# A change to a kernel

A Trainium2 kernel in raw Bass. Each change is traced through the code before it is run; then its result is given, and at the end why.

## The inputs

The reference program's inputs, by name, type and shape:

~~~text
L0_attn_x: float32 [2, 2048, 128]
L0_attn_Wdt: float32 [128, 128]
L0_attn_bdt: float32 [128]
L0_attn_WB: float32 [16, 128]
L0_attn_WC: float32 [16, 128]
L0_attn_A_log: float32 [128, 16]
L0_attn_Dp: float32 [128]
L0_ffn_router_w: float32 [64, 128]
L0_ffn_correction_bias: float32 [64]
L0_ffn_up_w: float32 [64, 128, 64]
L0_ffn_down_w: float32 [64, 64, 128]
L0_ffn_shared_up_w: float32 [128, 256]
L0_ffn_shared_down_w: float32 [256, 128]
~~~

## The kernel

This version passes the check below. Parts that the changes do not touch are left out, as marked.

~~~python
from contextlib import ExitStack
import numpy as np
import concourse.bass as bass
from concourse import mybir
F32 = mybir.dt.float32
F32R = mybir.dt.float32r
BF16 = mybir.dt.bfloat16
I32 = mybir.dt.int32
ALU = mybir.AluOpType
ACT = mybir.ActivationFunctionType
AX = mybir.AxisListType
P = 128
LOG1P = [0.999999970540657, -0.49999501516787703, 0.33319271342517287, -0.24844369892616386,
         0.19111431081225275, -0.13674769707020493, 0.07836166803754308, -0.029588507405152252,
         0.005253457800249444]
NORM_LIMIT = 20.0
SAFE_SQUARE = NORM_LIMIT * NORM_LIMIT * 0.99
DT_MID, DT_HALF = (0.1 + 0.001) / 2, (0.1 - 0.001) / 2
def layer_program(nc, x_in, wdt_in, bdt_in, wb_in, wc_in, alog_in, dp_in, rw_in, cbias_in,
                  up_in, down_in, sup_in, sdown_in, out):
    BATCH, SEQ, D = x_in.shape
    N = wb_in.shape[0]
    E, _, I = up_in.shape
    SH = sup_in.shape[1]
    T = BATCH * SEQ
    CT = 512
    NCH = T // CT
    CPB = SEQ // CT
    KB = CT // P
    PAIRS = E // 2
    SHP = SH // P
    SLOTS = PAIRS + SHP
    QUARTERS = 4
    G, TOPG = 8, 4
    EG = E // G
    x_flat = x_in.rearrange("b l d -> (b l) d")
    out_flat = out.rearrange("b l d -> (b l) d")
    def x_chunk(c):
        return x_flat[bass.ds(c * CT, CT), :].rearrange("(k p) d -> p k d", p=P)
    def out_chunk(c):
        return out_flat[bass.ds(c * CT, CT), :].rearrange("(k p) d -> p k d", p=P)
    def col(v):
        return v.rearrange("(p a) -> p a", a=1)
    with ExitStack() as ctx:
        def sb(name, shape, dt=F32):
            return ctx.enter_context(nc.sbuf_tensor(name, shape, dt))
        def sem(name):
            return ctx.enter_context(nc.semaphore(name))
        up_hi, up_lo = sb("up_hi", [P, E * I], F32R), sb("up_lo", [P, E * I], F32R)
# ... lines 50 to 52 left out
        proj_hi, proj_lo = sb("proj_hi", [P, 3, P], F32R), sb("proj_lo", [P, 3, P], F32R)
        onehot_e = sb("onehot_e", [P, E, I], F32R)
        onehot_bc = sb("onehot_bc", [P, 2 * N], F32R)
        ident = sb("ident", [P, P])
        a16 = sb("a16", [P, N])
        dtbias, dtmid = sb("dtbias", [P, 1]), sb("dtmid", [P, 1])
        bdt, dp = sb("bdt", [P, 1]), sb("dp", [P, 1])
        keep = sb("keep", [P, NCH])
        cbias = sb("cbias", [P, E])
        halves = sb("halves", [P, KB])
        dt_all, dtx_all, rest = sb("dt_all", [P, T]), sb("dtx_all", [P, T]), sb("rest", [P, T])
# ... lines 64 to 70 left out
        zt, wexp, poly, zpos = sb("zt", [P, CT]), sb("wexp", [P, CT]), sb("poly", [P, CT]), sb("zpos", [P, CT])
# ... lines 72 to 86 left out
        prod, yacc = sb("prod", [P, 2, CT]), sb("yacc", [P, CT])
        ot, xr, res = sb("ot", [P, CT]), sb("xr", [P, KB, D]), sb("res", [P, KB, D])
        gmax = sb("gmax", [P, NCH])
        gm1, gmt, flag = sb("gm1", [P, 1]), sb("gmt", [1, 1]), sb("flag", [1, 1], I32)
        colb = sb("colb", [P, 2, P], F32R)
        ones = relu[:, 0, 0:P]
        bcs, hs, da = (relu[:, 1, o:o + 2 * w].rearrange("p (b n) -> p b n", b=2)
                       for o, w in ((0, 2 * N), (128, N), (192, N)))
        junk, ss, nrm, scl = sb("junk", [P, 2, N]), sb("ss", [P, 2]), sb("nrm", [P, 2]), sb("scl", [P, 2])
        up_raw = rest
        small = dt_all[:, 0:3 * P].rearrange("p (a k) -> p a k", a=3)
        sup_raw = dt_all[:, 3 * P:3 * P + SH]
        alog = dt_all[:, 1024:1024 + N]
        th = dt_all[:, 1088:1088 + N]
        ea = dt_all[:, 1152:1152 + N]
        ident_r = dtx_all[:, 0:P]
        oh64 = dtx_all[:, P:P + E]
        smallt = dtx_all[:, 512:512 + 3 * P]
        def bank(name):
            return ctx.enter_context(nc.psum_tensor(name, [P, CT], F32))
        U = [bank("U0"), bank("U1")]
        CB = bank("CB")
        DN = bank("DN")
        BB, BCC = bank("BB"), bank("BCC")
        GR = bank("GR")
        M = bank("M")
        w_small, w_late, w_sdown = sem("w_small"), sem("w_late"), sem("w_sdown")
        w_up = [sem(f"w_up{q}") for q in range(QUARTERS)]
        w_down = [sem(f"w_down{q}") for q in range(QUARTERS)]
        const_ready, pool_init = sem("const_ready"), sem("pool_init")
        wt_ready, proj_ready, up_high, up_split, act_init, dve_init = (
            sem("wt_ready"), sem("proj_ready"), sem("up_high"), sem("up_split"), sem("act_init"), sem("dve_init"))
# ... lines 119 to 122 left out
        z_done, z_copied, sp_ready, th_ready, dt_ready, dtx_ready = (
            sem("z_done"), sem("z_copied"), sem("sp_ready"), sem("th_ready"),
            sem("dt_ready"), sem("dtx_ready"))
        bc_done, bchi_ready, bclo_ready = sem("bc_done"), sem("bchi_ready"), sem("bclo_ready")
        lg_done, lg_copied, lgt_done, sig_exp = sem("lg_done"), sem("lg_copied"), sem("lgt_done"), sem("sig_exp")
        poly_added, poly_scaled = sem("poly_added"), sem("poly_scaled")
        sig_one, sig_ready, sfc_ready = sem("sig_one"), sem("sig_ready"), sem("sfc_ready")
        cc_ready, ct_done, chi_ready, clo_ready = sem("cc_ready"), sem("ct_done"), sem("chi_ready"), sem("clo_ready")
        up_done, relu_done, sq_done, cb_done, mul_done, down_done = (
            sem("up_done"), sem("relu_done"), sem("sq_done"), sem("cb_done"), sem("mul_done"), sem("down_done"))
        tanh_done, exp_done, bb_done, bcc_done, db_done, scan_done = (
            sem("tanh_done"), sem("exp_done"), sem("bb_done"), sem("bcc_done"), sem("db_done"), sem("scan_done"))
        ym_done, yacc_done, carry_done, gram_done = (
            sem("ym_done"), sem("yacc_done"), sem("carry_done"), sem("gram_done"))
        dn_copied = sem("dn_copied")
        ot_ready, ot_done, res_ready, diag_done, gmax_done = (
            sem("ot_ready"), sem("ot_done"), sem("res_ready"), sem("diag_done"), sem("gmax_done"))
        g_end, flag_ready = sem("g_end"), sem("flag_ready")
        ot_begun = sem("ot_begun")
        passed = sem("passed")
        s_step_dve = sem("s_step_dve")
        s_col, s_bc, s_exp, s_ss, s_norm, s_sqrt, s_ot, s_otd, s_res, s_store, s_xr = (
            sem("s_col"), sem("s_bc"), sem("s_exp"), sem("s_ss"), sem("s_norm"),
            sem("s_sqrt"), sem("s_ot"), sem("s_otd"), sem("s_res"), sem("s_store"), sem("s_xr"))
        def wait(eng, s, value):
            if not isinstance(value, int) or value > 0:
                eng.wait_ge(s, value)
        def alone(eng):
            eng.sem_inc(passed, 1)
        def act_at(slot):
            return zt[:, :] if slot == SLOTS - 1 else act[:, slot % 3, :]
        def sl(c):
            return bass.ds(c * CT, CT)
        def par(c):
            return bass.ds((c % 2) * CT, CT)
        STEPS = len(LOG1P) - 1
        DVE_PREP = 22
        POOL_PREP = 2
        class Chain:
            def __init__(self, eng, s, base):
                self.eng, self.s, self.base, self.n = eng, s, base, 0
            def then(self, ins):
                ins.then_inc(self.s, 1)
                self.n += 1
            def wait(self, by_itself=False):
                wait(self.eng, self.s, self.base + self.n)
                if by_itself:
                    alone(self.eng)
        block = ctx.enter_context(nc.Block())
        @block.sync
        def _(sp):
            sp.dma_start(xs[:, :, :], x_chunk(0)).then_inc(x_loaded, 16)
            for r in range(P // (2 * N)):
                sp.dma_start(small[2 * N * r:2 * N * r + N, 1, :], wb_in).then_inc(w_small, 16)
                sp.dma_start(small[2 * N * r + N:2 * N * (r + 1), 1, :], wc_in).then_inc(w_small, 16)
            sp.dma_start(small[:, 0, :], wdt_in).then_inc(w_small, 16)
            for r in range(P // E):
                sp.dma_start(small[E * r:E * (r + 1), 2, :], rw_in).then_inc(w_small, 16)
            sp.dma_start(alog, alog_in).then_inc(w_late, 16)
            sp.dma_start(bdt[:, :], col(bdt_in)).then_inc(w_late, 16)
            sp.dma_start(dp[:, :], col(dp_in)).then_inc(w_late, 16)
            sp.dma_start(cbias[:, :], cbias_in.rearrange("(a e) -> a e", a=1).broadcast_to([P, E])).then_inc(w_late, 16)
            sp.dma_start(sup_raw, sup_in).then_inc(w_late, 16)
            for q in range(QUARTERS):
                e0, e1 = q * E // QUARTERS, (q + 1) * E // QUARTERS
                sp.dma_start(up_raw[:, e0 * I:e1 * I].rearrange("p (e i) -> p e i", i=I),
                             up_in[e0:e1].rearrange("e h i -> h e i")).then_inc(w_up[q], 16)
                sp.dma_start(down[:, e0 // 2:e1 // 2, :],
                             down_in[e0:e1].rearrange("(j e) i h -> (e i) j h", e=2)).then_inc(w_down[q], 16)
            sp.dma_start(sdown[:, :, :], sdown_in.rearrange("(j p) h -> p j h", p=P)).then_inc(w_sdown, 16)
            def transfers(c, first, last):
                if not first:
                    sp.dma_start(xr[:, :, :], x_chunk(c - 1)).then_inc(xr_loaded, 16)
                if not last:
                    wait(sp, xn_ready, c + 1)
                    alone(sp)
                    sp.dma_start(xs[:, :, :], x_chunk(c + 1)).then_inc(x_loaded, 16)
                if not first:
                    wait(sp, res_ready, c)
                    alone(sp)
                    sp.dma_start(out_chunk(c - 1), res[:, :, :]).then_inc(stored, 16)
                    sp.wait_ge(stored, 16 * c)
                    alone(sp)
            transfers(0, True, False)
            with sp.Fori(1, NCH - 1) as c:
                transfers(c, False, False)
            transfers(NCH - 1, False, True)
            transfers(NCH, False, True)
            sp.wait_ge(flag_ready, 1)
            safe = sp.value_load(flag[0:1, 0:1])
            with sp.If(safe == 0):
                with sp.Fori(0, NCH) as c:
                    sp.dma_start(xr[:, :, :], x_chunk(c)).then_inc(s_xr, 16)
                    sp.wait_ge(s_res, c + 1)
                    alone(sp)
                    sp.dma_start(out_chunk(c), res[:, :, :]).then_inc(s_store, 16)
                    sp.wait_ge(s_store, 16 * (c + 1))
                    alone(sp)
        @block.gpsimd
        def _(pool):
            g = nc.gpsimd
            n_init = [0]
            def init(ins):
                ins.then_inc(pool_init, 1)
                n_init[0] += 1
                pool.wait_ge(pool_init, n_init[0])
# ... lines 229 to 240 left out
            g.memset(gmt[:, :], 0.0).then_inc(const_ready, 1)
            def prep(pc, slot):
                chain = chains["p"]
                if slot == 1:
                    pool.wait_ge(var_ready, pc + 1)
                    alone(pool)
                    chain.then(g.tensor_scalar(vare[:, :], mv[:, :, 1], 1e-5, None, ALU.add))
                    chain.wait(True)
                    g.tensor_tensor(rstd[:, :], vare[:, :], halves[:, :], ALU.pow).then_inc(rstd_ready, 1)
                if slot == 7:
                    pool.wait_ge(xlo_ready, pc + 1)
                    pool.wait_ge(xhi_ready, pc + 1)
                    alone(pool)
                    chain.then(g.tensor_tensor(xt[:, :], x_hi[:, par(pc)].bitcast(F32),
                                               x_lo[:, par(pc)].bitcast(F32), ALU.add))
                k, odd = divmod(slot - 11, 2)
                if 0 <= k < STEPS and not odd:
                    pool.wait_ge(poly_added, pc * STEPS + k + 1)
                    g.tensor_tensor(poly[:, :], poly[:, :], wexp[:, :], ALU.mult).then_inc(poly_scaled, 1)
                if slot == 11 + 2 * STEPS:
                    pool.wait_ge(poly_scaled, (pc + 1) * STEPS)
                    g.tensor_tensor(poly[:, :], poly[:, :], zpos[:, :], ALU.add).then_inc(sp_ready, 1)
                if slot == 17:
                    pool.wait_ge(sig_ready, pc + 1)
                    alone(pool)
                    g.tensor_tensor(sfc[:, :, :], sig[:, :, :], cbias[:, :].unsqueeze(1).broadcast_to([P, KB, E]),
                                    ALU.add).then_inc(sfc_ready, 1)
                if slot == 30:
                    pool.wait_ge(dt_ready, pc + 1)
                    alone(pool)
                    if isinstance(pc, int) and pc == 0:
                        pool.wait_ge(up_split, 1)
                    g.tensor_tensor(rest[:, sl(pc)], xt[:, :], dp[:, 0:1].broadcast_to([P, CT]), ALU.mult)
                    g.tensor_tensor(dtx_all[:, sl(pc)], dt_all[:, sl(pc)], xt[:, :], ALU.mult).then_inc(dtx_ready, 1)
            def split_up(q):
                cols = slice(q * E * I // QUARTERS, (q + 1) * E * I // QUARTERS)
                pool.wait_ge(up_high, q + 1)
                g.tensor_tensor(up_lo[:, cols], up_raw[:, cols], up_hi[:, cols].bitcast(F32),
                                ALU.subtract).then_inc(up_split, 1)
            def out_begin(c):
                wait(pool, yacc_done, (c + 1) * (N - 1))
                alone(pool)
                g.tensor_tensor(ot[:, :], rest[:, sl(c)], yacc[:, :], ALU.add).then_inc(ot_begun, 1)
            def out_end(c):
                pool.wait_ge(dn_copied, c + 1)
                pool.wait_ge(ot_begun, c + 1)
                alone(pool)
                g.tensor_tensor(rest[:, sl(c)], rest[:, sl(c)], zt[:, :], ALU.add)
                g.tensor_tensor(ot[:, :], ot[:, :], zt[:, :], ALU.add).then_inc(ot_ready, 1)
            def main(c, slot):
                if slot % 2 == 0 and 2 <= slot <= 2 * N:
                    n = slot // 2 - 1
                    pool.wait_ge(scan_done, c * N + n + 1)
                    alone(pool)
                    nxt = NCH - 1 if isinstance(c, int) and c == NCH - 1 else c + 1
                    g.tensor_tensor(carry[:, n:n + 1], h[:, n % 2, CT - 1:CT], keep[:, bass.ds(nxt, 1)],
                                    ALU.mult).then_inc(carry_done, 1)
                    if n:
                        pool.wait_ge(ym_done, c * N + n + 1)
                        wait(pool, yacc_done, c * (N - 1) + n - 1)
                        g.tensor_tensor(yacc[:, :], yacc[:, :], prod[:, n % 2, :], ALU.add).then_inc(yacc_done, 1)
            chains = {}
            def chunk(c, first, last):
                if not last:
                    chains["p"] = Chain(pool, pool_prep, (c + 1) * POOL_PREP)
                for slot in range(SLOTS):
                    if slot == 0 and not first:
                        out_begin(c - 1)
                    if first and slot in (2, 6, 10):
                        split_up(1 + (slot - 2) // 4)
                    if slot == 3 and not first:
                        out_end(c - 1)
                    main(c, slot)
                    if not last:
                        prep(c + 1, slot)
                assert last or chains["p"].n == POOL_PREP, chains["p"].n
            chains["p"] = Chain(pool, pool_prep, 0)
            for slot in range(SLOTS):
                if slot == 28:
                    split_up(0)
                if slot == 17:
                    pool.wait_ge(w_late, 5 * 16)
                prep(0, slot)
            chunk(0, True, False)
            with pool.Fori(1, NCH - 1) as c:
                chunk(c, False, False)
            chunk(NCH - 1, False, True)
            out_begin(NCH - 1)
            out_end(NCH - 1)
        @block.scalar
        def _(act_e):
            a = nc.scalar
            def late():
              act_e.wait_ge(w_late, 5 * 16)
              a.activation(th, alog, ACT.Tanh, scale=0.1).then_inc(act_init, 1)
              act_e.wait_ge(act_init, 1)
              a.activation(ea, th, ACT.Exp, scale=10.0).then_inc(act_init, 1)
              a.activation(sup_hi[:, :], sup_raw, ACT.Copy).then_inc(act_init, 1)
            act_e.wait_ge(wt_ready, 3)
            a.activation(proj_hi[:, :, :].rearrange("p a k -> p (a k)"), M[:, 0:3 * P], ACT.Copy).then_inc(proj_ready, 1)
            def prep(pc, slot):
                if slot == 6:
                    act_e.wait_ge(xt_done, pc + 1)
                    alone(act_e)
                    a.activation(x_hi[:, par(pc)], M[:, :], ACT.Copy).then_inc(xhi_ready, 1)
                if slot == 11:
                    act_e.wait_ge(lg_done, pc + 1)
                    a.activation(logit[:, :], M[:, :], ACT.Copy).then_inc(lg_copied, 1)
                if slot == 13:
                    act_e.wait_ge(lgt_done, pc + 1)
                    a.activation(sig[:, :, :].rearrange("p k e -> p (k e)"), M[:, 0:KB * E], ACT.Exp,
                                 scale=-1.0).then_inc(sig_exp, 1)
                    act_e.wait_ge(sig_exp, pc + 1)
                    alone(act_e)
                    a.activation(sig[:, :, :], sig[:, :, :], ACT.Copy, bias=1.0).then_inc(sig_one, 1)
                if slot == 9:
                    act_e.wait_ge(z_done, pc + 1)
                    wait(act_e, sp_ready, pc)
                    if not isinstance(pc, int) or pc > 1:
                        act_e.wait_ge(ot_ready, pc - 1)
                    a.activation(zt[:, :], M[:, :], ACT.Identity, bias=bdt[:, 0:1]).then_inc(z_copied, 1)
                    act_e.wait_ge(z_copied, pc + 1)
                    a.activation(wexp[:, :], zt[:, :], ACT.Abs).then_inc(act_prep, 1)
                if slot == 10:
                    a.activation(zpos[:, :], zt[:, :], ACT.Relu)
                    act_e.wait_ge(act_prep, 2 * pc + 1)
                    a.activation(wexp[:, :], wexp[:, :], ACT.Exp, scale=-1.0).then_inc(act_prep, 1)
                    act_e.wait_ge(act_prep, 2 * pc + 2)
                    alone(act_e)
                    if not isinstance(pc, int) or pc > 1:
                        act_e.wait_ge(gmax_done, pc - 1)
                    a.activation(poly[:, :], wexp[:, :], ACT.Copy, scale=LOG1P[-1], bias=LOG1P[-2]).then_inc(poly_added, 1)
                k, odd = divmod(slot - 12, 2)
                if 0 <= k < STEPS - 1 and not odd:
                    act_e.wait_ge(poly_scaled, pc * STEPS + k + 1)
                    a.activation(poly[:, :], poly[:, :], ACT.Copy, bias=LOG1P[STEPS - 2 - k]).then_inc(poly_added, 1)
                if slot == 16:
                    act_e.wait_ge(bc_done, pc + 1)
                    alone(act_e)
                    a.activation(bc_all[:, sl(pc)], M[:, :], ACT.Copy).then_inc(bchi_ready, 1)
                if slot == 28:
                    act_e.wait_ge(sp_ready, pc + 1)
                    a.activation(zt[:, :], poly[:, :], ACT.Tanh, scale=0.5 / DT_HALF,
                                 bias=dtbias[:, 0:1]).then_inc(th_ready, 1)
                if slot == 29:
                    act_e.wait_ge(th_ready, pc + 1)
                    alone(act_e)
                    a.activation(dt_all[:, sl(pc)], zt[:, :], ACT.Identity, scale=2.0 * DT_HALF,
                                 bias=dtmid[:, 0:1]).then_inc(dt_ready, 1)
                if slot == 32:
                    act_e.wait_ge(ct_done, pc + 1)
                    alone(act_e)
                    a.activation(comb[:, par(pc)], M[:, :], ACT.Copy).then_inc(chi_ready, 1)
            def main(c, slot):
                s = c * SLOTS + slot
                n = slot // 2
                act_e.wait_ge(up_done, s + 1)
                wait(act_e, sq_done, s - 1)
                a.activation(relu[:, slot % 2, :], U[slot % 2][:, :], ACT.Relu).then_inc(relu_done, 1)
                if n < N and slot % 2 == 0:
                    wait(act_e, scan_done, c * N + n - 1)
                    alone(act_e)
                    a.activation(decay[:, n % 2, :], dt_all[:, sl(c)], ACT.Tanh, scale=a16[:, n:n + 1]).then_inc(tanh_done, 1)
                if n < N and slot % 2 == 1:
                    act_e.wait_ge(tanh_done, c * N + n + 1)
                    a.activation(decay[:, n % 2, :], decay[:, n % 2, :], ACT.Exp, scale=16.0).then_inc(exp_done, 1)
                act_e.wait_ge(relu_done, s + 1)
                if slot < PAIRS:
                    wait(act_e, mul_done, c * PAIRS + slot - 1)
                    dst = sq[:, slot % 2, :]
                else:
                    act_e.wait_ge(down_done, s - 2)
                    if slot == SLOTS - 1:
                        act_e.wait_ge(dt_ready, c + 1)
                    dst = act_at(slot)
                a.activation(dst, relu[:, slot % 2, :], ACT.Square).then_inc(sq_done, 1)
            def dn_copy(c):
                act_e.wait_ge(down_done, (c + 1) * SLOTS)
                a.activation(zt[:, :], DN[:, :], ACT.Copy).then_inc(dn_copied, 1)
            def split_up(q):
                cols = slice(q * E * I // QUARTERS, (q + 1) * E * I // QUARTERS)
                act_e.wait_ge(w_up[q], 16)
                a.activation(up_hi[:, cols], up_raw[:, cols], ACT.Copy).then_inc(up_high, 1)
            def chunk(c, first, last):
                for slot in range(SLOTS):
                    if slot == 3 and not first:
                        dn_copy(c - 1)
                    if slot == 0:
                        act_e.wait_ge(dt_ready, c + 1)
                    main(c, slot)
                    if not last:
                        prep(c + 1, slot)
            for slot in range(SLOTS):
                if slot == 7:
                    late()
                if slot in (14, 18, 22, 26):
                    split_up((slot - 14) // 4)
                if slot == 28:
                    act_e.wait_ge(dve_init, 4)
                prep(0, slot)
            chunk(0, True, False)
            with act_e.Fori(1, NCH - 1) as c:
                chunk(c, False, False)
            chunk(NCH - 1, False, True)
            dn_copy(NCH - 1)
            act_e.wait_ge(flag_ready, 1)
            safe = act_e.value_load(flag[0:1, 0:1])
            with act_e.If(safe == 0):
                with act_e.Fori(0, SEQ) as t:
                    for b in range(2):
                        i = a.activation(da[:, b, :], a16[:, :], ACT.Tanh, scale=dt_all[:, bass.ds(t + b * SEQ, 1)])
                    i.then_inc(s_exp, 1)
                    act_e.wait_ge(s_exp, 2 * t + 1)
                    a.activation(da[:, :, :], da[:, :, :], ACT.Exp, scale=16.0).then_inc(s_exp, 1)
                    act_e.wait_ge(s_norm, t + 1)
                    a.activation(nrm[:, :], M[:, 64:66], ACT.Sqrt).then_inc(s_sqrt, 1)
        @block.vector
        def _(dve):
            v = nc.vector
            v.memset(dtbias[:, :], -0.5 * DT_MID / DT_HALF).then_inc(dve_init, 1)
            v.memset(dtmid[:, :], DT_MID).then_inc(dve_init, 1)
            dve.wait_ge(const_ready, 1)
            v.tensor_copy(onehot_bc[:, :], oh64[:, 0:2 * N])
            def constants(slot):
                if slot == 2:
                    dve.wait_ge(proj_ready, 1)
                    v.tensor_tensor(proj_lo[:, :, :].rearrange("p a k -> p (a k)"), M[:, 0:3 * P],
                                    proj_hi[:, :, :].rearrange("p a k -> p (a k)").bitcast(F32),
                                    ALU.subtract).then_inc(proj_ready, 1)
                if slot == 8:
                    dve.wait_ge(act_init, 3)
                    v.tensor_scalar(a16[:, :], ea, -1.0 / 16, None, ALU.mult).then_inc(dve_init, 1)
                    v.tensor_tensor(sup_lo[:, :], sup_raw, sup_hi[:, :].bitcast(F32), ALU.subtract)
                if slot == 14:
                    v.tensor_copy(onehot_e[:, :, :], oh64.unsqueeze(2).broadcast_to([P, E, I])).then_inc(dve_init, 1)
            def dup(t, n):
                return t.unsqueeze(2).broadcast_to([P, KB * G, n])
            RECIP_AT = {14: [0], 15: [1, 2], 16: [3]}
            def prep(pc, slot):
                ch = chains["v"]
                def op(f, *args, **kw):
                    ch.wait(f in (v.max, v.match_replace))
                    ch.then(f(*args, **kw))
                if slot == -0.5:
# ... lines 485 to 487 left out
                    ch.then(i)
                    ch.wait(True)
                    for k in range(KB):
                        i = v.bn_aggr(mv[:, k, :], stats[:, k, :])
# ... lines 492 to 499 left out
                if slot == 7:
                    dve.wait_ge(xhi_ready, pc + 1)
                    v.tensor_tensor(x_lo[:, par(pc)], M[:, :], x_hi[:, par(pc)].bitcast(F32),
                                    ALU.subtract).then_inc(xlo_ready, 1)
                if slot == 17:
                    dve.wait_ge(bchi_ready, pc + 1)
                    v.tensor_tensor(bc_all[E:P, sl(pc)], M[E:P, :], bc_all[E:P, sl(pc)].bitcast(F32),
                                    ALU.subtract).then_inc(bclo_ready, 1)
                for k in RECIP_AT.get(slot, []):
                    if k == 0:
# ... lines 510 to 533 left out
                if slot == 21:
                    ch.wait(True)
                    for k in range(KB):
                        i = v.max(gtop[:, k, :], g1a[:, k * G:(k + 1) * G])
# ... lines 538 to 540 left out
                if slot == 22:
                    ch.wait(True)
                    for k in range(KB):
                        groups = slice(k * G, (k + 1) * G)
# ... lines 545 to 554 left out
                if slot in (24, 25):
                    ch.wait(True)
                    for k in range(KB // 2) if slot == 24 else range(KB // 2, KB):
                        i = v.max(top8[:, k, :], masked[:, k, :])
                    ch.then(i)
                if slot in (25.5, 26.5):
                    ch.wait(True)
                    for k in range(KB // 2) if slot == 25.5 else range(KB // 2, KB):
                        i = v.match_replace(out=picked[:, k, :], in_to_replace=top8[:, k, :],
# ... lines 564 to 582 left out
                if slot == 33:
                    dve.wait_ge(chi_ready, pc + 1)
                    v.tensor_tensor(comb[E:P, par(pc)], M[E:P, :], comb[E:P, par(pc)].bitcast(F32),
                                    ALU.subtract).then_inc(clo_ready, 1)
            def mul(c, slot):
                s = c * SLOTS + slot
                m = c * PAIRS + slot
                dve.wait_ge(sq_done, s + 1)
                dve.wait_ge(cb_done, m + 1)
                wait(dve, down_done, s - 2)
                v.tensor_tensor(act_at(slot), sq[:, slot % 2, :], CB[:, :], ALU.mult).then_inc(mul_done, 1)
            def ymul(c, n):
                dve.wait_ge(scan_done, c * N + n + 1)
                dve.wait_ge(bcc_done, c * N + n + 1)
                if n == 0:
                    wait(dve, ot_begun, c)
                    dst = yacc[:, :]
                else:
                    wait(dve, yacc_done, c * (N - 1) + n - 2)
                    dst = prod[:, n % 2, :]
                v.tensor_tensor(dst, h[:, n % 2, :], BCC[:, :], ALU.mult).then_inc(ym_done, 1)
            diag = poly[:, :].rearrange("p (k t) -> p k t", k=KB)
            def norms(c, part):
                if part == 0:
                    dve.wait_ge(gram_done, (c + 1) * N)
                    v.tensor_tensor(diag, GR[:, :].rearrange("p (k t) -> p k t", k=KB),
                                    ident[:, :].unsqueeze(1).broadcast_to([P, KB, P]), ALU.mult).then_inc(diag_done, 1)
                else:
                    dve.wait_ge(diag_done, c + 1)
                    v.tensor_reduce(gmax[:, bass.ds(c, 1)], diag, axis=AX.XY, op=ALU.max).then_inc(gmax_done, 1)
            def result(c):
                dve.wait_ge(ot_done, c + 1)
                dve.wait_ge(xr_loaded, 16 * (c + 1))
                v.tensor_tensor(res[:, :, :], M[:, :].rearrange("p (k d) -> p k d", k=KB), xr[:, :, :],
                                ALU.add).then_inc(res_ready, 1)
            chains = {}
            def chunk(c, first, last):
                if not last:
                    chains["v"] = Chain(dve, dve_prep, (c + 1) * DVE_PREP)
                for slot in range(SLOTS):
                    n = slot // 2
                    if slot == 0:
                        dve.wait_ge(dtx_ready, c + 1)
                    if 1 <= slot <= PAIRS:
                        mul(c, slot - 1)
                    if slot % 2 == 0 and 1 <= n <= N:
                        ymul(c, n - 1)
                    if slot == 0 and not first:
                        norms(c - 1, 0)
                    if not last:
                        prep(c + 1, slot - 0.5)
                    if slot == 5 and not first:
                        result(c - 1)
                    if slot % 2 == 0 and n < N:
                        dve.wait_ge(bb_done, c * N + n + 1)
                        wait(dve, scan_done, c * N + n)
                        v.tensor_tensor(db[:, :], dtx_all[:, sl(c)], BB[:, :], ALU.mult).then_inc(db_done, 1)
                    if slot == 9 and not first:
                        norms(c - 1, 1)
                    if slot % 2 == 1 and n < N:
                        dve.wait_ge(db_done, c * N + n + 1)
                        dve.wait_ge(exp_done, c * N + n + 1)
                        wait(dve, gram_done, c * N + n - 1)
                        wait(dve, carry_done, c * N + max(n - 1, 0))
                        initial = 0.0 if first else carry[:, n:n + 1]
                        v.tensor_tensor_scan(h[:, n % 2, :], decay[:, n % 2, :], db[:, :], initial,
                                             ALU.mult, ALU.add).then_inc(scan_done, 1)
                    if not last:
                        prep(c + 1, slot)
                assert last or chains["v"].n == DVE_PREP, chains["v"].n
            chains["v"] = Chain(dve, dve_prep, 0)
            for slot in range(SLOTS):
                prep(0, slot - 0.5)
                constants(slot)
                prep(0, slot)
            chunk(0, True, False)
            with dve.Fori(1, NCH - 1) as c:
                chunk(c, False, False)
            chunk(NCH - 1, False, True)
            norms(NCH - 1, 0)
            norms(NCH - 1, 1)
            result(NCH - 1)
            dve.wait_ge(gmax_done, NCH)
            v.tensor_reduce(gm1[:, :], gmax[:, :], axis=AX.X, op=ALU.max).then_inc(g_end, 1)
            dve.wait_ge(g_end, 2)
            v.tensor_reduce(gmt[:, :], GR[0:1, 0:P], axis=AX.X, op=ALU.max).then_inc(g_end, 1)
            dve.wait_ge(g_end, 3)
            v.tensor_scalar(flag[:, :], gmt[:, :], SAFE_SQUARE, None, ALU.is_lt).then_inc(flag_ready, 1)
            dve.wait_ge(flag_ready, 1)
            safe = dve.value_load(flag[0:1, 0:1])
            with dve.If(safe == 0):
                v.memset(ones[:, :], 1.0)
                v.memset(hs[:, :, :], 0.0).then_inc(s_step_dve, 1)
                STEP = 11
                with dve.Fori(0, SEQ) as t:
                    cnt = [0]
                    def link(ins):
                        ins.then_inc(s_step_dve, 1)
                        cnt[0] += 1
                    def linked():
                        dve.wait_ge(s_step_dve, t * STEP + cnt[0] + 1)
# ... lines 684 to 717 left out
                with dve.Fori(0, NCH) as c:
                    v.tensor_tensor(ot[:, :], rest[:, sl(c)], dt_all[:, sl(c)], ALU.add).then_inc(s_ot, 1)
                    dve.wait_ge(s_otd, c + 1)
                    dve.wait_ge(s_xr, 16 * (c + 1))
                    v.tensor_tensor(res[:, :, :], M[:, :].rearrange("p (k d) -> p k d", k=KB), xr[:, :, :],
                                    ALU.add).then_inc(s_res, 1)
        @block.tensor
        def _(pe):
            mm = nc.tensor.matmul
            def three(dst, hi, lo, cols, start=True, stop=True):
                mm(dst, hi, x_hi[:, cols], start=start, stop=False)
                mm(dst, hi, x_lo[:, cols], start=False, stop=False)
                return mm(dst, lo, x_hi[:, cols], start=False, stop=stop)
            def transposes(src):
                for k in range(KB):
                    i = nc.tensor.transpose(M[:, k * P:(k + 1) * P], src(k), ident[:, :])
                return i
            pe.wait_ge(const_ready, 1)
            pe.wait_ge(w_small, 16 * (2 * (P // (2 * N)) + 1 + P // E))
            for k in range(3):
                nc.tensor.transpose(M[:, k * P:(k + 1) * P], small[:, k, :], ident[:, :]).then_inc(wt_ready, 1)
            def prep(pc, slot):
                if slot == 6:
                    pe.wait_ge(xn_ready, pc + 1)
                    if not isinstance(pc, int) or pc > 1:
                        pe.wait_ge(res_ready, pc - 1)
                    transposes(lambda k: xn[:, k, :]).then_inc(xt_done, 1)
                if slot == 8:
                    pe.wait_ge(xlo_ready, pc + 1)
                    three(M[:, :], proj_hi[:, 0, :], proj_lo[:, 0, :], par(pc)).then_inc(z_done, 1)
                if slot == 10:
                    pe.wait_ge(z_copied, pc + 1)
                    three(M[:, :], proj_hi[:, 2, :], proj_lo[:, 2, :], par(pc)).then_inc(lg_done, 1)
                if slot == 12:
                    pe.wait_ge(lg_copied, pc + 1)
                    alone(pe)
                    for k in range(KB):
                        i = nc.tensor.transpose(M[:, k * E:(k + 1) * E], logit[0:E, k * P:(k + 1) * P], ident[0:E, 0:E])
                    i.then_inc(lgt_done, 1)
                if slot == 15:
                    pe.wait_ge(sig_exp, pc + 1)
                    three(M[:, :], proj_hi[:, 1, :], proj_lo[:, 1, :], par(pc)).then_inc(bc_done, 1)
                if slot == 32:
                    pe.wait_ge(cc_ready, pc + 1)
                    transposes(lambda k: cc[:, k, :, :].rearrange("p r e -> p (r e)")).then_inc(ct_done, 1)
            def down_mm(c, slot):
                s = c * SLOTS + slot
                if slot < PAIRS:
                    pe.wait_ge(mul_done, c * PAIRS + slot + 1)
                    w, a = down[:, slot, :], act_at(slot)
                else:
                    pe.wait_ge(sq_done, s + 1)
                    w, a = sdown[:, slot - PAIRS, :], act_at(slot)
                mm(DN[:, :], w, a, start=slot == 0, stop=slot == SLOTS - 1).then_inc(down_done, 1)
            def cb_mm(c, slot):
                wait(pe, mul_done, c * PAIRS + slot)
                mm(CB[:, :], onehot_e[:, 2 * slot:2 * slot + 2, :].rearrange("p e i -> p (e i)"),
                   comb[:, par(c)], start=True, stop=True).then_inc(cb_done, 1)
            def gram(c, n):
                pe.wait_ge(scan_done, c * N + n + 1)
                if n == 0:
                    wait(pe, diag_done, c)
                pe.wait_ge(ym_done, c * N + n + 1)
                top = h[:, n % 2, :].bitcast(BF16).rearrange("p (t two) -> p t two", two=2)
                for k in range(KB):
                    hb = top[:, k * P:(k + 1) * P, 1]
                    i = mm(GR[:, k * P:(k + 1) * P], hb, hb, start=n == 0 and k == 0,
                           stop=n == N - 1 and k == KB - 1, skip_group_check=True)
                i.then_inc(gram_done, 1)
            def chunk(c, first, last):
                for slot in range(SLOTS):
                    s = c * SLOTS + slot
                    n = slot // 2
                    if slot == 0:
                        pe.wait_ge(xlo_ready, c + 1)
                    if first and slot % (PAIRS // QUARTERS) == 0 and slot < PAIRS:
                        pe.wait_ge(up_split, slot // (PAIRS // QUARTERS) + 1)
                    wait(pe, relu_done, s - 1)
                    w = slice(slot * P, (slot + 1) * P)
                    if slot < PAIRS:
                        three(U[slot % 2][:, :], up_hi[:, w], up_lo[:, w], par(c)).then_inc(up_done, 1)
                    else:
                        w = slice((slot - PAIRS) * P, (slot - PAIRS + 1) * P)
                        three(U[slot % 2][:, :], sup_hi[:, w], sup_lo[:, w], par(c)).then_inc(up_done, 1)
                    if 1 <= slot <= PAIRS:
                        if slot == 1:
                            pe.wait_ge(clo_ready, c + 1)
                        cb_mm(c, slot - 1)
                    if 3 < slot:
                        if first and (slot - 3) % (PAIRS // QUARTERS) == 0 and slot - 3 < PAIRS:
                            pe.wait_ge(w_down[(slot - 3) // (PAIRS // QUARTERS)], 16)
                        down_mm(c, slot - 3)
                    elif slot < 3 and not first:
                        down_mm(c - 1, SLOTS - 3 + slot)
                    if slot % 2 == 0 and n < N:
                        wait(pe, db_done, c * N + n)
                        mm(BB[:, :], onehot_bc[:, n:n + 1].broadcast_to([P, P]), bc_all[:, sl(c)],
                           start=True, stop=True).then_inc(bb_done, 1)
                    if slot % 2 == 1 and n < N:
                        wait(pe, ym_done, c * N + n)
                        mm(BCC[:, :], onehot_bc[:, N + n:N + n + 1].broadcast_to([P, P]), bc_all[:, sl(c)],
                           start=True, stop=True).then_inc(bcc_done, 1)
                    if slot % 2 == 1 and 1 <= n <= N:
                        gram(c, n - 1)
                    if slot == 3:
                        if first:
                            pe.wait_ge(w_down[0], 16)
                        wait(pe, dn_copied, c)
                        down_mm(c, 0)
                    if slot == 5 and not first:
                        out_mm(c - 1)
                    if not last:
                        prep(c + 1, slot)
            def out_mm(c):
                pe.wait_ge(ot_ready, c + 1)
                if isinstance(c, int) and c == NCH - 1:
                    pe.wait_ge(res_ready, c)
                else:
                    pe.wait_ge(clo_ready, c + 2)
                transposes(lambda k: ot[:, k * P:(k + 1) * P]).then_inc(ot_done, 1)
            pe.wait_ge(proj_ready, 2)
            for slot in range(SLOTS):
                prep(0, slot)
# ... lines 841 to 849 left out
            pe.wait_ge(g_end, 1)
            mm(GR[0:1, 0:P], gm1[:, 0:1], ident[:, :], start=True, stop=True).then_inc(g_end, 1)
            pe.wait_ge(flag_ready, 1)
            pe.wait_ge(res_ready, NCH)
            safe = pe.value_load(flag[0:1, 0:1])
            with pe.If(safe == 0):
                with pe.Fori(0, SEQ) as t:
# ... lines 857 to 860 left out
                    pe.wait_ge(s_ss, t + 1)
                    mm(M[:, 64:66], ones[:, :], ss[:, :], start=True, stop=True).then_inc(s_norm, 1)
                with pe.Fori(0, NCH) as c:
                    pe.wait_ge(s_ot, c + 1)
                    transposes(lambda k: ot[:, k * P:(k + 1) * P]).then_inc(s_otd, 1)
_INS = ['L0_attn_x', 'L0_attn_Wdt', 'L0_attn_bdt', 'L0_attn_WB', 'L0_attn_WC', 'L0_attn_A_log', 'L0_attn_Dp',
        'L0_ffn_router_w', 'L0_ffn_correction_bias', 'L0_ffn_up_w', 'L0_ffn_down_w', 'L0_ffn_shared_up_w',
        'L0_ffn_shared_down_w']
def kernel(**inputs):
# ... lines 870 to 873 left out
    for name in _INS:
        a = np.ascontiguousarray(inputs[name])
        arrays[f"in_{name}"] = a
        args.append(nc.dram_tensor(f"in_{name}", a.shape, mybir.dt.from_np(a.dtype), kind="ExternalInput").ap())
    out = nc.dram_tensor("out_0", arrays["in_L0_attn_x"].shape, F32, kind="ExternalOutput").ap()
# ... lines 879 to 882 left out
~~~

## The check

Each version is built for the chip and then run in the instruction-level simulator with its race detector on. The run must end, and the outputs must be finite and agree with the reference within bounds. A version can fail by a data race, a semaphore race, a deadlock, NaN or inf, wrong values, a read of memory that it has not written, or a refusal by the build. The simulator fills memory that was never written with NaN and refuses most reads of bytes that still belong to an earlier tile. The race detector takes semaphore waits and drains, with what follows from them, as order. Queue order serves between TensorE's matmuls and transposes, except in the row-tile case below; on another engine it does not order a compute instruction's write after an earlier compute instruction's read, whatever the distance. It also counts as data races, when nothing orders them, two engines on one PSUM bank and 32-partition quadrant, reads included; two matmuls from different row tiles of one tiling mode into one bank and quadrant; and two Pool instructions in which different Q7 cores both read or both write the same 16 partitions, the cores being counted from each operand's start partition. A wait on an engine's compute instruction covers its earlier compute instructions. Most reads of SBUF or PSUM bytes last written under another tensor's name are refused, padding included.

## Change 1, to the kernel above

~~~diff
--- before.py
+++ after.py
@@ -93,15 +93,19 @@
         bcs, hs, da = (relu[:, 1, o:o + 2 * w].rearrange("p (b n) -> p b n", b=2)
                        for o, w in ((0, 2 * N), (128, N), (192, N)))
         junk, ss, nrm, scl = sb("junk", [P, 2, N]), sb("ss", [P, 2]), sb("nrm", [P, 2]), sb("scl", [P, 2])
+        PARTS = [(0, 1, P), (1, P // (2 * N), 2 * N), (2, P // E, E)]
+        def proj_part(t, k, reps, width):
+            return t[:, k, :].rearrange("p (r w) -> p r w", r=reps)
+        def transposed(k, reps, width):
+            start = (0, P, P + 2 * N)[k]
+            return M[:, start:start + width].unsqueeze(1).broadcast_to([P, reps, width])
         up_raw = rest
-        small = dt_all[:, 0:3 * P].rearrange("p (a k) -> p a k", a=3)
+        small = dt_all[:, 0:2 * P].rearrange("p (a k) -> p a k", a=2)
         sup_raw = dt_all[:, 3 * P:3 * P + SH]
         alog = dt_all[:, 1024:1024 + N]
         th = dt_all[:, 1088:1088 + N]
         ea = dt_all[:, 1152:1152 + N]
-        ident_r = dtx_all[:, 0:P]
         oh64 = dtx_all[:, P:P + E]
-        smallt = dtx_all[:, 512:512 + 3 * P]
         def bank(name):
             return ctx.enter_context(nc.psum_tensor(name, [P, CT], F32))
         U = [bank("U0"), bank("U1")]
@@ -134,7 +138,7 @@
             sem("tanh_done"), sem("exp_done"), sem("bb_done"), sem("bcc_done"), sem("db_done"), sem("scan_done"))
         ym_done, yacc_done, carry_done, gram_done = (
             sem("ym_done"), sem("yacc_done"), sem("carry_done"), sem("gram_done"))
-        dn_copied = sem("dn_copied")
+        dn_copied, rest_done = sem("dn_copied"), sem("rest_done")
         ot_ready, ot_done, res_ready, diag_done, gmax_done = (
             sem("ot_ready"), sem("ot_done"), sem("res_ready"), sem("diag_done"), sem("gmax_done"))
         g_end, flag_ready = sem("g_end"), sem("flag_ready")
@@ -172,17 +176,10 @@
         @block.sync
         def _(sp):
             sp.dma_start(xs[:, :, :], x_chunk(0)).then_inc(x_loaded, 16)
-            for r in range(P // (2 * N)):
-                sp.dma_start(small[2 * N * r:2 * N * r + N, 1, :], wb_in).then_inc(w_small, 16)
-                sp.dma_start(small[2 * N * r + N:2 * N * (r + 1), 1, :], wc_in).then_inc(w_small, 16)
             sp.dma_start(small[:, 0, :], wdt_in).then_inc(w_small, 16)
-            for r in range(P // E):
-                sp.dma_start(small[E * r:E * (r + 1), 2, :], rw_in).then_inc(w_small, 16)
-            sp.dma_start(alog, alog_in).then_inc(w_late, 16)
-            sp.dma_start(bdt[:, :], col(bdt_in)).then_inc(w_late, 16)
-            sp.dma_start(dp[:, :], col(dp_in)).then_inc(w_late, 16)
-            sp.dma_start(cbias[:, :], cbias_in.rearrange("(a e) -> a e", a=1).broadcast_to([P, E])).then_inc(w_late, 16)
-            sp.dma_start(sup_raw, sup_in).then_inc(w_late, 16)
+            sp.dma_start(small[0:N, 1, :], wb_in).then_inc(w_small, 16)
+            sp.dma_start(small[N:2 * N, 1, :], wc_in).then_inc(w_small, 16)
+            sp.dma_start(small[2 * N:2 * N + E, 1, :], rw_in).then_inc(w_small, 16)
             for q in range(QUARTERS):
                 e0, e1 = q * E // QUARTERS, (q + 1) * E // QUARTERS
                 sp.dma_start(up_raw[:, e0 * I:e1 * I].rearrange("p (e i) -> p e i", i=I),
@@ -281,12 +278,13 @@
                 wait(pool, yacc_done, (c + 1) * (N - 1))
                 alone(pool)
                 g.tensor_tensor(ot[:, :], rest[:, sl(c)], yacc[:, :], ALU.add).then_inc(ot_begun, 1)
-            def out_end(c):
+            def out_end(c, last=False):
                 pool.wait_ge(dn_copied, c + 1)
                 pool.wait_ge(ot_begun, c + 1)
                 alone(pool)
-                g.tensor_tensor(rest[:, sl(c)], rest[:, sl(c)], zt[:, :], ALU.add)
-                g.tensor_tensor(ot[:, :], ot[:, :], zt[:, :], ALU.add).then_inc(ot_ready, 1)
+                if not last:
+                    g.tensor_tensor(ot[:, :], ot[:, :], zt[:, :], ALU.add).then_inc(ot_ready, 1)
+                g.tensor_tensor(rest[:, sl(c)], rest[:, sl(c)], zt[:, :], ALU.add).then_inc(rest_done, 1)
             def main(c, slot):
                 if slot % 2 == 0 and 2 <= slot <= 2 * N:
                     n = slot // 2 - 1
@@ -316,8 +314,6 @@
                 assert last or chains["p"].n == POOL_PREP, chains["p"].n
             chains["p"] = Chain(pool, pool_prep, 0)
             for slot in range(SLOTS):
-                if slot == 28:
-                    split_up(0)
                 if slot == 17:
                     pool.wait_ge(w_late, 5 * 16)
                 prep(0, slot)
@@ -326,18 +322,25 @@
                 chunk(c, False, False)
             chunk(NCH - 1, False, True)
             out_begin(NCH - 1)
-            out_end(NCH - 1)
+            out_end(NCH - 1, True)
         @block.scalar
         def _(act_e):
             a = nc.scalar
+            act_e.dma_start(alog, alog_in).then_inc(w_late, 16)
+            act_e.dma_start(sup_raw, sup_in).then_inc(w_late, 16)
+            act_e.dma_start(bdt[:, :], col(bdt_in)).then_inc(w_late, 16)
+            act_e.dma_start(dp[:, :], col(dp_in)).then_inc(w_late, 16)
+            act_e.dma_start(cbias[:, :], cbias_in.rearrange("(a e) -> a e", a=1).broadcast_to([P, E])).then_inc(w_late, 16)
             def late():
               act_e.wait_ge(w_late, 5 * 16)
               a.activation(th, alog, ACT.Tanh, scale=0.1).then_inc(act_init, 1)
               act_e.wait_ge(act_init, 1)
               a.activation(ea, th, ACT.Exp, scale=10.0).then_inc(act_init, 1)
               a.activation(sup_hi[:, :], sup_raw, ACT.Copy).then_inc(act_init, 1)
-            act_e.wait_ge(wt_ready, 3)
-            a.activation(proj_hi[:, :, :].rearrange("p a k -> p (a k)"), M[:, 0:3 * P], ACT.Copy).then_inc(proj_ready, 1)
+            act_e.wait_ge(wt_ready, 2)
+            for part in PARTS:
+                i = a.activation(proj_part(proj_hi, *part), transposed(*part), ACT.Copy)
+            i.then_inc(proj_ready, 1)
             def prep(pc, slot):
                 if slot == 6:
                     act_e.wait_ge(xt_done, pc + 1)
@@ -357,7 +360,7 @@
                     act_e.wait_ge(z_done, pc + 1)
                     wait(act_e, sp_ready, pc)
                     if not isinstance(pc, int) or pc > 1:
-                        act_e.wait_ge(ot_ready, pc - 1)
+                        act_e.wait_ge(rest_done, pc - 1)
                     a.activation(zt[:, :], M[:, :], ACT.Identity, bias=bdt[:, 0:1]).then_inc(z_copied, 1)
                     act_e.wait_ge(z_copied, pc + 1)
                     a.activation(wexp[:, :], zt[:, :], ACT.Abs).then_inc(act_prep, 1)
@@ -433,8 +436,8 @@
             for slot in range(SLOTS):
                 if slot == 7:
                     late()
-                if slot in (14, 18, 22, 26):
-                    split_up((slot - 14) // 4)
+                if slot in (12, 18, 22, 26):
+                    split_up((12, 18, 22, 26).index(slot))
                 if slot == 28:
                     act_e.wait_ge(dve_init, 4)
                 prep(0, slot)
@@ -442,6 +445,7 @@
             with act_e.Fori(1, NCH - 1) as c:
                 chunk(c, False, False)
             chunk(NCH - 1, False, True)
+            act_e.wait_ge(ot_ready, NCH)
             dn_copy(NCH - 1)
             act_e.wait_ge(flag_ready, 1)
             safe = act_e.value_load(flag[0:1, 0:1])
@@ -462,16 +466,22 @@
             dve.wait_ge(const_ready, 1)
             v.tensor_copy(onehot_bc[:, :], oh64[:, 0:2 * N])
             def constants(slot):
-                if slot == 2:
+                if slot == 3:
                     dve.wait_ge(proj_ready, 1)
-                    v.tensor_tensor(proj_lo[:, :, :].rearrange("p a k -> p (a k)"), M[:, 0:3 * P],
-                                    proj_hi[:, :, :].rearrange("p a k -> p (a k)").bitcast(F32),
-                                    ALU.subtract).then_inc(proj_ready, 1)
+                    for part in PARTS:
+                        i = v.tensor_tensor(proj_part(proj_lo, *part), transposed(*part),
+                                            proj_part(proj_hi.bitcast(F32), *part), ALU.subtract)
+                    i.then_inc(proj_ready, 1)
                 if slot == 8:
                     dve.wait_ge(act_init, 3)
                     v.tensor_scalar(a16[:, :], ea, -1.0 / 16, None, ALU.mult).then_inc(dve_init, 1)
                     v.tensor_tensor(sup_lo[:, :], sup_raw, sup_hi[:, :].bitcast(F32), ALU.subtract)
-                if slot == 14:
+                if slot == 12:
+                    dve.wait_ge(up_high, 1)
+                    split = slice(0, E * I // QUARTERS)
+                    v.tensor_tensor(up_lo[:, split], up_raw[:, split], up_hi[:, split].bitcast(F32),
+                                    ALU.subtract).then_inc(up_split, 1)
+                if slot == 7:
                     v.tensor_copy(onehot_e[:, :, :], oh64.unsqueeze(2).broadcast_to([P, E, I])).then_inc(dve_init, 1)
             def dup(t, n):
                 return t.unsqueeze(2).broadcast_to([P, KB * G, n])
@@ -653,16 +663,20 @@
             chains["v"] = Chain(dve, dve_prep, 0)
             for slot in range(SLOTS):
                 prep(0, slot - 0.5)
+                prep(0, slot)
                 constants(slot)
-                prep(0, slot)
             chunk(0, True, False)
             with dve.Fori(1, NCH - 1) as c:
                 chunk(c, False, False)
             chunk(NCH - 1, False, True)
             norms(NCH - 1, 0)
             norms(NCH - 1, 1)
+            dve.wait_ge(down_done, NCH * SLOTS)
+            dve.wait_ge(ot_begun, NCH)
+            v.tensor_tensor(ot[:, :], ot[:, :], DN[:, :], ALU.add).then_inc(ot_ready, 1)
             result(NCH - 1)
             dve.wait_ge(gmax_done, NCH)
+            dve.wait_ge(rest_done, NCH)
             v.tensor_reduce(gm1[:, :], gmax[:, :], axis=AX.X, op=ALU.max).then_inc(g_end, 1)
             dve.wait_ge(g_end, 2)
             v.tensor_reduce(gmt[:, :], GR[0:1, 0:P], axis=AX.X, op=ALU.max).then_inc(g_end, 1)
@@ -733,9 +747,10 @@
                     i = nc.tensor.transpose(M[:, k * P:(k + 1) * P], src(k), ident[:, :])
                 return i
             pe.wait_ge(const_ready, 1)
-            pe.wait_ge(w_small, 16 * (2 * (P // (2 * N)) + 1 + P // E))
-            for k in range(3):
-                nc.tensor.transpose(M[:, k * P:(k + 1) * P], small[:, k, :], ident[:, :]).then_inc(wt_ready, 1)
+            pe.wait_ge(w_small, 16 * 4)
+            nc.tensor.transpose(M[:, 0:P], small[:, 0, :], ident[:, :]).then_inc(wt_ready, 1)
+            rows = 2 * N + E
+            nc.tensor.transpose(M[:, P:P + rows], small[0:rows, 1, :], ident[0:rows, 0:rows]).then_inc(wt_ready, 1)
             def prep(pc, slot):
                 if slot == 6:
                     pe.wait_ge(xn_ready, pc + 1)
~~~

### Trace

1. The diff, hunk by hunk.
- H1: adds `PARTS`, `proj_part`, `transposed` (step-0 views of bank M); `small` shrinks to 2·P columns of `dt_all`; `ident_r` and `smallt` are removed.
- H2: new semaphore `rest_done`.
- H3: SP loads four pieces on `w_small`; the five `w_late` DMAs leave SP.
- H4: Pool `out_end` swaps its two adds, skips the `ot` add when last, and increments `rest_done`.
- H5: Pool prologue loses `split_up(0)`; the final `out_end` gets `last=True`.
- H6: ACT issues the `w_late` DMAs; `proj_hi` comes from three copies after `wt_ready` 2.
- H7: ACT slot 9 waits on `rest_done` instead of `ot_ready`.
- H8: ACT `split_up(0)` moves from slot 14 to 12; `ot_ready` NCH is awaited before the last `dn_copy`.
- H9: DVE `proj_lo` moves to slot 3, the quarter-0 `up_lo` goes to slot 12, `onehot_e` moves to slot 7; `constants` now follows `prep`.
- H10: DVE tail adds DN into `ot` and waits on `rest_done` NCH.
- H11: PE waits for `w_small` 64 and does two transposes.

2. Sizes. `bc_all[E:P]` and `comb[E:P]` halves give E = 64. The `hs` and `da` offsets, 64 apart, and `onehot_bc` from `oh64[:, 0:2*N]` fit N = 16. PAIRS = 32. Slot 33 is used, so SLOTS ≥ 34. `rows` = 96.

3. Removed names. No printed line uses `ident_r` or `smallt`. The Pool init (lines 229 to 240) is left out and is not guessed at.

4. Weight layout. `small[:,1,:]` receives rows 0:16 (wb), 16:32 (wc) and 32:96 (rw). The transpose reads only `small[0:96,1,:]` with `ident[0:96,0:96]` and writes M[:,128:224].
- Part 1 reads M[:,128:160] four times, which matches the old wb|wc repetition.
- Part 2 reads M[:,160:224] twice, which matches the old two copies of rw.
- No unwritten column is read.
- Four DMAs give 64 and PE waits for the full 64. `wt_ready` reaches 2.
- The step-0 dimension is a free dimension; the partitions still come from dim 0. DVE has one PSUM input and one SBUF input.

5. Bank M at the start. ACT's third copy increments `proj_ready`, covering the first two. DVE reads M after `proj_ready` 1. PE waits `proj_ready` 2 before `prep(0, slot)`. The three engines use M in series. `proj_hi.bitcast(F32)` is applied to the tensor handle and then sliced; the Trainium skill does not say whether that form builds, so it stays a small open risk.

6. Can DVE block before `constants(3)`? It runs `prep(0,-0.5)` to `prep(0,3)` first. PE's first prep step is slot 6, so these early DVE steps depend on `x_loaded` and Pool's `rstd_ready`, which need no PE prep result. Part of DVE prep is left out here.

7. `dve_init`. Two memsets, `onehot_e` at slot 7 and `a16` at slot 8 still total 4, the value ACT waits for at slot 28. `sup_lo` now follows the fourth increment, so does anything order it before `dt_all` is overwritten at ACT slot 29? `sup_raw` is `dt_all[:, 384:384+SH]`, which overlaps `sl(0)`. Previously `onehot_e` at slot 14 covered it.
- ACT slot 29 follows `ct_done`-free code, so the chain has to go through Pool: ACT slot 28 waits `sp_ready` 1.
- Pool's slot 27 add follows Pool slot 17's `pool.wait_ge(sig_ready, pc+1)`.
- The chain `sig_exp`, `sig_one`, then the reciprocals at DVE slots 14 to 16 places `sig_ready` on DVE after slot 8. Its increment sits in left-out lines, next to `RECIP_AT`.
- A wait on that DVE instruction covers the earlier `sup_lo`, so the read is ordered.
- `oh64` in `dtx_all`, read at slot 7, is covered by the same chain before Pool slot 30.

8. `up_split` now has two incrementing engines. DVE adds 1 at prologue slot 12. Pool adds 1 each at chunk-0 slots 2, 6 and 10. Can Pool's increment meet a wait for value 1?
- Pool prologue slot 30 runs `pool.wait_ge(up_split, 1)` before any Pool increment is issued, so only DVE's increment meets it, and Pool's increments follow it.
- PE waits 1 at chunk-0 slot 0 and 2, 3, 4 at slots 8, 16, 24. Each value has one producer.
- `rest[:, sl(0)]` overwrites `up_raw` quarter 0 after that wait, and DVE's read followed `up_high` 1, which covers ACT's read.

9. Does slot 12 deadlock? DVE slot 12 waits `up_high` 1. ACT issues `split_up(0)` at the head of slot 12, after slot 11's `lg_done` wait. That wait needs PE slot 10, then `z_copied`, `z_done` and `xlo_ready` from DVE slot 7. `late()` at ACT slot 7 waits only on ACT's own DMAs and on `act_init` from ACT's own activation. None of these needs DVE past slot 8, so there is no cycle.

10. `zt` in the steady state. Take chunk c = 1, where `out_end(0)` runs at Pool slot 3.
- The `rest` add is now last and `rest_done` = 1 covers both reads of `zt`.
- ACT `prep(2, 9)` waits `rest_done` ≥ 1. In general chunk c has count c and pc − 1 = c, so the numbers agree.
- PE `out_mm(0)` waits `ot_ready` 1, the `ot` write.
- Does anything else rely on `ot_ready` covering the `rest` add? In the last chunk there is no prep, and ACT writes `zt` at slot SLOTS−1 (`act_at`). Pool's `rest` add in `out_end(NCH-2)` reads `zt` at Pool slot 3.
- ACT slot 33 waits `down_done` s−2, which is PE's `down_mm` of slot 30 issued at PE slot 33. It follows `gram` waits on `scan_done`. The scan of n = 15 waits `carry_done` c·N+14, which Pool increments after slot 3. That closes it.
- The fallback's read of `rest` follows `dve.wait_ge(rest_done, NCH)`, and other engines follow through `flag_ready`.

11. The tail.
- `ot_ready` is NCH−1 after `out_end(NCH-2)`. DVE's add makes it NCH. Is it ordered after Pool's increments? DVE waits `ot_begun` NCH, a later Pool instruction, which covers them.
- The same wait covers `out_begin`'s write of `ot`. That write against PE's earlier read of `ot` is unchanged: `yacc_done` follows `ym_done` and `bcc_done`, issued after `out_mm`.
- DN: DVE reads after `down_done` NCH·SLOTS. ACT reads DN only after `ot_ready` NCH. The Trainium skill, "PSUM — Partial Sum Buffer", counts two readers of one bank and quadrant as a collision, and that wait separates them.
- Cycle test: DVE needs `ot_begun` NCH, from Pool `out_begin`, which needs `yacc_done` only. `down_done` needs `sq_done` from ACT's chunk, issued before ACT's new wait. Then `ot_ready` → `dn_copy` → `dn_copied` NCH → Pool `rest` add → `rest_done` NCH → DVE. `result(NCH-1)` needs `ot_done` from PE `out_mm(NCH-1)`, which waits `ot_ready` NCH and `res_ready` NCH−1. PE's tail is left out. The printed waits form no cycle.
- Values: ot = rest + yacc + DN, as before, with `rest` read before its update because `out_end` waits `ot_begun`.

12. Waits on `ot_ready` at middle values. PE waits c+1 for c < NCH−1, met by Pool's increment alone, since DVE's increment comes after all of them. `w_late` still takes five DMAs to 80 and is awaited only at 80.

13. Weighing. No certain fault appears in the printed lines. The riskiest new access is DVE's read of DN beside ACT's, closed by `act_e.wait_ge(ot_ready, NCH)`. Next is `sup_raw` against the `dt_all` write, closed through `sig_ready` and `sp_ready`. The residual risks are a use of `ident_r` in left-out lines and the handle bitcast. The forecast is a pass.

Verdict before the run: it passes the check (chance of passing: 72 in 100).

### Result

The version passed the check.

## Why change 1 passed

A near version failed with a data race:

~~~text
PsumBankConflict: PSUM bank conflict (core 0): DVE READ(DN) and the earlier Activation READ(DN) both use PSUM bank 3, partitions 0-31, and nothing orders them: the earlier instruction is Activation instruction #983 and engine DVE is only synchronized with Activation instructions through #982.
Prior Instruction I-1968 : ACT Activation wait:S[down_done]>=272 out=[dt.float32@zt_set:[[512, 128], [1, 512]]] in=[dt.float32@DN_set:[[512, 128], [1, 512]], 0, 1, 0] func=ActivationFunctionType.Copy  update:S[dn_copied]++1
[cut]
~~~

From that version to this one:

~~~diff
--- before.py
+++ after.py
@@ -446,4 +446,5 @@
                 chunk(c, False, False)
             chunk(NCH - 1, False, True)
+            act_e.wait_ge(ot_ready, NCH)
             dn_copy(NCH - 1)
             act_e.wait_ge(flag_ready, 1)
~~~

The change gives bank `DN` a second reader in the tail. Earlier only ACT read it, in `dn_copy`. Now DVE also runs `v.tensor_tensor(ot[:, :], ot[:, :], DN[:, :], ALU.add).then_inc(ot_ready, 1)`. Both reads wait on the same count of `down_done`, NCH·SLOTS, so that wait orders each after the last matmul but not against the other.

The near version lacked `act_e.wait_ge(ot_ready, NCH)`. Its message names DVE READ(DN) against Activation READ(DN) in bank 3, partitions 0-31. The prior instruction I-1968 copies `DN` to `zt` after `down_done` ≥ 272 and increments `dn_copied`; it is likely `dn_copy(NCH - 1)`. DVE's other wait, `ot_begun` NCH, comes from Pool's `out_begin`, which precedes Pool's wait for `dn_copied` NCH and so does not cover that copy.

The deciding rule: two engines on one PSUM bank and quadrant collide, reads included. It stands in the check's text and in the Trainium skill, "PSUM — Partial Sum Buffer", and the message agrees with both.

With the line, Pool brings `ot_ready` only to NCH−1, since `last` skips its add. The value NCH arrives when DVE's read completes, and ACT reads afterwards. DVE waits for `rest_done` NCH only after that add, so no cycle forms. A chip run of either version: not run.

The trace in hindsight. Step 11 decided it: "ACT reads DN only after `ot_ready` NCH".

Step 7 is right in "Previously `onehot_e` at slot 14 covered it": `dve_init` 4 is awaited by ACT in the slot loop at slot 28 and did cover `sup_lo`. The step's replacement chain, however, rested on a `sig_ready` increment in left-out lines. Step 10 names the wrong scan: at PE slot 33 `down_mm` is issued before `gram(c, 15)`, so ACT's wait there covers only the scan of n = 14. That scan waits for `carry_done` c·N+13, which Pool also increments after slot 3, so the step's conclusion holds.

Steps 3 and 6 and PE's tail in step 11 also rested on left-out lines. Step 2 inferred N = 16; the message's 272 fits SLOTS = 34 with NCH = 8. The pass settles, for build and simulator, the doubts on `ident_r`, `smallt`, `proj_hi.bitcast(F32)` and the `sup_raw` read.

To carry over. When a change adds a second engine that reads a PSUM bank, check for a wait between the two readers themselves. A shared wait on the matmul that filled the bank does not order them.
